# A change to a kernel

A Trainium2 kernel in raw Bass. Each change is traced through the code before it is run; then its result is given, and at the end why.

## The inputs

From the reference program:

~~~python
kernel_name = 'mk_conv_preact_d2_conv_nchw128_r2_3a5c0e'
~~~

The reference program's inputs, by name, type and shape:

~~~text
x: float32 [8, 64, 80, 80]
L0_conv_w_off: float32 [18, 64, 3, 3]
L0_conv_b_off: float32 [18]
L0_conv_w_conv: float32 [64, 64, 3, 3]
L0_conv_b_conv: float32 [64]
L1_conv_gamma: float32 [64]
L1_conv_beta: float32 [64]
L1_conv_w1: float32 [128, 64]
L1_conv_b1: float32 [128]
L1_conv_w2: float32 [64, 128]
L1_conv_b2: float32 [64]
~~~

## The kernel

This version passes the check below. Parts that the changes do not touch are left out, as marked.

~~~python
import itertools
from contextlib import ExitStack
import numpy as np
import concourse.bass as bass
from concourse import mybir
F32 = mybir.dt.float32
BF16 = mybir.dt.bfloat16
F16 = mybir.dt.float16
I32 = mybir.dt.int32
ALU = mybir.AluOpType
ACT = mybir.ActivationFunctionType
AX = mybir.AxisListType
N_IMG, C, H, W = 8, 64, 80, 80
PAIRS = N_IMG // 2
PX = H * W
P = 2 * C
TAPS = 9
GEN = 9
HID = 2 * C
WP = W + 2
HP = H + 2
BAND = 8
BANDS = H // BAND
LAST = PAIRS * BANDS
BPX = BAND * W
TILES = BPX // 128
NT = BANDS * TILES
ROWS = 4
CPX = ROWS * W
CHUNKS = H // ROWS
EPS = 1e-5
ENTRY = 2 * C
IMG_ENTRIES = W + PX
X0 = W + 1
SEG = 16
SPR = W // SEG
SLOTS = P // SEG
NSEG = H * SPR
AHEAD = 64
MAGIC = 12582912.0
STAT = 400
PIECES = 4
PIECE = PX // PIECES
PART = 4
LN_SHIFT = 2.0 ** 30
XBUFS = PAIRS
RING = 3
HALF_NT = NT // 2
ZRING = 3
_COLS = {}
# ... lines 51 to 56 left out
N_CONST = _n
def constants():
    c = np.zeros((P, N_CONST), np.float32)
    def put(name, a):
        c[:a.shape[0], _COLS[name][0]:_COLS[name][1]] = a
# ... lines 62 to 78 left out
    for name, part in (("hash_hi", code // 256 * 256), ("hash_lo", code % 256)):
        m = np.zeros((P, 32))
        m[k, k // C] = np.tile(part, 2)
# ... lines 82 to 85 left out
    put("iota", np.tile(np.arange(NSEG), (P, 1)))
    first = h[:, None] * W + np.arange(SPR) * SEG
    put("place", np.concatenate([first, first % W], 1))
    put("one", np.ones((P, 1)))
    put("order", h[:, None] * SPR + np.arange(SPR))
    j = np.arange(GEN)
    put("lower", np.tile((j[None, :] < j[:, None]).reshape(1, -1) * 1.0, (P, 1)))
    return c
class Chain:
    def __init__(self, eng, sem):
        self.eng, self.sem, self.n = eng, sem, 0
    def link(self, ins):
        ins.then_inc(self.sem, 1)
        self.n += 1
        self.eng.wait_ge(self.sem, self.n)
A_LEAD, D_LAG = 12, 14
NORM_IN = A_LEAD + 1
NORM_X1 = BANDS + 2
STAT_SLOTS = (-20, -18, -17, -15)
MAPS = D_LAG + BANDS
FIRST_SLOT, END_SLOT = -NORM_IN - 1, BANDS * (PAIRS - 1) + MAPS + 5
SHIFTS = [3 + 3 * (b % ZRING == 0 and b > 0) + 3 * (b % ZRING == ZRING - 1) + (b == 0) + (b == BANDS - 1) for b in range(BANDS)]
def shifts_before(i):
    return sum(SHIFTS[k % BANDS] for k in range(i))
def inside_all(i):
    return i if 0 <= i < LAST else None
def at_slot(s, offset):
    q, rest = divmod(s - offset, BANDS)
    return q if rest == 0 and 0 <= q < PAIRS else None
def program(nc, x_d, w_off_d, b_off_d, w_conv_d, b_conv_d, gamma_d, beta_d, w1_d, b1_d, w2_d, b2_d, const_d, tables, sums, kmap_d, out_d):
    with ExitStack() as ctx:
        def sb(name, shape, dt=F32):
            return ctx.enter_context(nc.sbuf_tensor(name, shape, dt))
        def sem(name):
            return ctx.enter_context(nc.semaphore(name))
        cst = sb("cst", [P, N_CONST])
        def const(name, rows=P):
            a, b = _COLS[name]
            return cst[0:rows, a:b]
        off_lhs = sb("off_lhs", [P, P])
        selz_h = sb("selz_h", [P, 12], F16)
        b_off_raw = sb("b_off_raw", [P, 2 * TAPS])
        conv_lhs = sb("conv_lhs", [P, 2, TAPS, C], F16)
        conv_scale = sb("conv_scale", [P, 4])
        ident_h = sb("ident_h", [P, P], F16)
        w1_dup = sb("w1_dup", [P, HID])
        w1_gain = sb("w1_gain", [P, 2, HID])
        w2_lhs = sb("w2_lhs", [HID, C])
        vec = sb("vec", [P, 8])
        b_conv, gamma, beta, b1, b2, b_both = (vec[:, k:k + 1] for k in range(6))
        grid_b = sb("grid_b", [P, NT, 2])
        hash_lhs = sb("hash_lhs", [P, 2, 32], BF16)
        blk_bf = sb("blk_bf", [P, 32], BF16)
        xb = [sb(f"xb{k}", [P, X0 + PX + 2 * W]) for k in range(XBUFS)]
        g_band = sb("g_band", [P, BPX])
        d_band = sb("d_band", [P, 2, BPX])
        m_band = sb("m_band", [96, BPX])
        e_band = sb("e_band", [P, 2, BPX])
        hid = sb("hid", [P, 2, 2, CPX])
        tok = sb("tok", [P, TILES, 2, C])
        zband = sb("zband", [P, BAND, WP], F16)
        zmoved = sb("zmoved", [P, (ZRING * BAND + 2) * W], F16)
        zeros_h = sb("zeros_h", [P, W], F16)
        zero_rows = sb("zero_rows", [W, C])
        gat = sb("gat", [P, 2, TILES, 2, 2 * ENTRY])
        idx_i = sb("idx_i", [P, NT, 2], I32)
        wgt = sb("wgt", [P, NT * 2, 4])
        wsplit = sb("wsplit", [P, TILES, 2, 2, C], F16)
        wring = sb("wring", [P, 2, RING * BAND + 2, WP], F16)
        xd = sb("xd", [P, 42, 42])
        up = sb("up", [P, BAND, 42])
        hsum = up[:].rearrange("p h w -> p (h w)")[:, 0:BAND * (W // 2)]
        s_band = sb("s_band", [P, BPX], BF16)
        q_band = sb("q_band", [P, BPX], BF16)
        raw = xb[PAIRS - 1]
        at = 0
        w_off_raw = raw[:, at:at + 2 * TAPS * TAPS]
        at += 2 * TAPS * TAPS
        conv_raw = raw[:, at:at + C * TAPS]
        at += C * TAPS
        conv_dup = raw[0:C, at:at + 2 * C * TAPS]
        at += 2 * C * TAPS
        w1_raw = raw[:, at:at + 2 * C].rearrange("p (a c) -> p a c", a=2)
        at += 2 * C
        w2_raw = raw[0:C, at:at + HID]
        stats = sb("stats", [P, CHUNKS * 6])
        stats_a = sb("stats_a", [P, 16 * 6])
# ... lines 173 to 212 left out
        def windows(dy):
            return bass.AP(patch[:].tensor, patch[:, 0, dy, 0:1].offset,
                           [list(patch[:].ap[0]), [1, 3], [3 * (SEG + 2), SLOTS], [1, SEG]])
        def split_pixels(t):
            return t.rearrange("p j (s w) -> p j s w", s=SLOTS)
        def band_of(buf, b):
            return buf[:, X0 + b * BPX:X0 + (b + 1) * BPX]
        def chunk_of(buf, b, k):
            return buf[:, X0 + (2 * b + k) * CPX:X0 + (2 * b + k + 1) * CPX]
        ps = ctx.enter_context(nc.psum_tensor("ps", [P, 8, 512], F32))
        flat = ps[:, :, :].rearrange("p b n -> p (b n)")
        TURN, CONV, TWO, FFN, SMALL = 0, 2, 4, 6, 7
        c_in = sem("c_in"); w_in = sem("w_in")
        setup_dve = sem("setup_dve"); setup_pe = sem("setup_pe"); ready = sem("ready")
        pool_zero = sem("pool_zero"); table_zero = sem("table_zero")
        x_in = [[sem(f"x_in{j}{k}") for k in range(PIECES)] for j in range(XBUFS)]
        dve = sem("dve"); act_own = sem("act_own")
        grp_in = sem("grp_in"); grp_out = sem("grp_out"); grp_in_a = sem("grp_in_a"); grp_out_a = sem("grp_out_a")
        ln_in = sem("ln_in"); ln_out = sem("ln_out"); ln_in_a = sem("ln_in_a"); ln_out_a = sem("ln_out_a")
        norm_a = sem("norm_a"); norm_b = sem("norm_b"); gain_ok = sem("gain_ok"); gain_ps = sem("gain_ps"); bias_ok = sem("bias_ok")
        g_ok = sem("g_ok")
        z_ps = sem("z_ps"); z_high = sem("z_high"); z_sb = sem("z_sb")
        t_ps = sem("t_ps"); tok_ok = sem("tok_ok")
        tok_out = sem("tok_out")
        z_shift = sem("z_shift")
        off_ps = sem("off_ps"); pos_ok = sem("pos_ok"); idx_ok = sem("idx_ok")
        gat_in = [sem(f"gat_in{k}") for k in range(2)]
        corners_ok = sem("corners_ok"); high_ok = sem("high_ok"); wtok_ok = sem("wtok_ok")
        w_ps = sem("w_ps"); w_sb = sem("w_sb")
        conv_ps = sem("conv_ps"); x1_ok = sem("x1_ok")
        d_ok = sem("d_ok"); feat_ok = sem("feat_ok"); e_ok = sem("e_ok")
        m_ps = sem("m_ps"); m_sb = sem("m_sb")
        m_out = sem("m_out")
        maps_in = sem("maps_in")
        sm_pe = sem("sm_pe"); sm_dve = sem("sm_dve")
        lst_ok = sem("lst_ok"); kmap_ok = sem("kmap_ok"); kmap_out = sem("kmap_out"); counts_in = sem("counts_in")
        r_act = sem("r_act"); r_dve = sem("r_dve"); r_pe = sem("r_pe"); r_own = sem("r_own"); ln_r = sem("ln_r")
        r_done = sem("r_done"); y_fix = sem("y_fix"); pair_done = sem("pair_done")
        h_ps = sem("h_ps"); h_sb = sem("h_sb"); f_ps = sem("f_ps")
        y_ok = sem("y_ok")
        y_out = [sem(f"y_out{k}") for k in range(2)]
        block = ctx.enter_context(nc.Block())
        def pair_rows(q, u):
            return BANDS // 2 * (q + 1)
        @block.sync
        def _(sp):
# ... lines 259 to 282 left out
                    sp.dma_start(tables[q][a + PX:a + PX + W, C:2 * C], zero_rows[:, :]).then_inc(table_zero, 16)
            load_x(1)
            load_x(2)
            def store_tokens(i):
                q, b = divmod(i, BANDS)
                sp.wait_ge(tok_ok, AHEAD + i + 1)
                for im in range(2):
                    for dy in range(2):
                        first = im * IMG_ENTRIES + W - dy * W + b * BPX
                        sp.dma_start(tables[q][first:first + BPX, dy * C:(dy + 1) * C].rearrange("(t p) c -> p t c", p=P),
                                     tok[:, :, im, :]).then_inc(tok_out, 16)
            def shift_taps(i):
                b = i % BANDS
                at = 1 + BAND * (b % ZRING)
                copies = [(at, 0, BAND)]
                if b % ZRING == 0 and b > 0:
                    copies.append((1 + BAND * ZRING, 0, 1))
                if b % ZRING == ZRING - 1:
                    copies.append((0, BAND - 1, 1))
                sp.wait_ge(z_sb, AHEAD + i + 1)
                sp.wait_ge(off_ps, AHEAD + (i if b == 0 else i - 1))
                for to, first, rows in copies:
                    for dx in range(3):
                        sp.dma_start(zmoved[dx:P - 16:PART, to * W:(to + rows) * W].rearrange("p (h w) -> p h w", w=W),
                                     zband[dx:P - 16:PART, first:first + rows, dx:dx + W]).then_inc(z_shift, 16)
                if b == 0:
                    sp.dma_start(zmoved[0:P - 16, 0:W], zeros_h[0:P - 16, :]).then_inc(z_shift, 16)
                if b == BANDS - 1:
                    sp.dma_start(zmoved[0:P - 16, (at + BAND) * W:(at + BAND + 1) * W], zeros_h[0:P - 16, :]).then_inc(z_shift, 16)
            def store_sums(i):
                q, b = divmod(i, BANDS)
                sp.wait_ge(m_sb, AHEAD + 2 * i + 2)
                if b == 0 and q:
                    sp.wait_ge(maps_in, 16 * 4 * q)
                for k in (2, 1, 0):
                    sp.dma_start(sums[k][:, b * BPX:(b + 1) * BPX], m_band[32 * k:32 * k + 2, :]).then_inc(m_out, 16)
            def store_y(i):
                q, b = divmod(i, BANDS)
                u = i % 2
                sp.wait_ge(y_ok, AHEAD + 2 * i + 2)
                sp.dma_start(out_d[q][:, b * BPX:(b + 1) * BPX], e_band[:, u]).then_inc(y_out[u], 16)
            def load_maps(q):
                sp.wait_ge(m_out, AHEAD + 16 * 3 * BANDS * (q + 1))
                for kind in range(3):
                    sp.dma_start(maps[:, kind], sums[kind].rearrange("i (h w) -> h i w", w=W)).then_inc(maps_in, 16)
# ... lines 328 to 331 left out
            def special(q):
                sp.wait_ge(lst_ok, q + 1)
                runs_here = sp.value_load(runs[0:1, 0:1], min_val=1, max_val=NSEG // SLOTS)
                before = sp.value_load(runs[0:1, 1:2], min_val=0, max_val=NSEG // SLOTS * PAIRS)
                sp.wait_ge(kmap_out, 16 * (q + 1))
                with sp.Fori(0, runs_here) as i:
                    for slot in range(SLOTS):
                        px = sp.value_load(lst[0:1, bass.ds(i * SLOTS + slot, 1)], min_val=0, max_val=PX - SEG)
                        if slot == 0:
                            sp.wait_ge(r_done, AHEAD + before + i)
                        sp.dma_start(counts_b[slot * SEG:(slot + 1) * SEG, :], kmap_d[bass.ds(px, SEG), :]).then_inc(counts_in, 16)
            for s in range(FIRST_SLOT, END_SLOT):
                a, m = inside_all(s + A_LEAD), inside_all(s - D_LAG)
                if s == 0:
                    sp.wait_ge(ready, 3)
# ... lines 347 to 349 left out
                if at_slot(s, MAPS + 3) is not None:
                    store_counts(at_slot(s, MAPS + 3))
                if a is not None and a % BANDS == 1:
                    shift_taps(a - 1)
                if a is not None:
                    store_tokens(a)
                if m is not None:
                    store_sums(m)
                    store_y(m)
                if a is not None and a % BANDS > 0:
                    shift_taps(a)
                if at_slot(s, MAPS + 4) is not None:
                    special(at_slot(s, MAPS + 4))
        @block.gpsimd
        def _(pool):
            for counter in (d_ok, z_ps, t_ps, wtok_ok, z_sb, z_high, tok_ok, w_sb, w_ps, x1_ok, m_ps, m_sb, feat_ok, h_sb, f_ps, y_ok, e_ok,
                            r_done, conv_ps, off_ps, tok_out, m_out, z_shift, *y_out):
                pool.sem_inc(counter, AHEAD)
            nc.gpsimd.memset(zero_rows[:, :], 0.0).then_inc(pool_zero, 1)
            nc.gpsimd.memset(zeros_h[:, :], 0.0).then_inc(pool_zero, 1)
            nc.gpsimd.memset(zband[:], 0.0).then_inc(pool_zero, 1)
            nc.gpsimd.memset(zmoved[:, :], 0.0).then_inc(pool_zero, 1)
            nc.gpsimd.memset(wring[:], 0.0).then_inc(pool_zero, 1)
            nc.gpsimd.memset(patch[:], 0.0).then_inc(pool_zero, 1)
            for k in range(PAIRS):
                if k == PAIRS - 1:
                    pool.wait_ge(ready, 3)
                nc.gpsimd.memset(xb[k][:, 0:X0], 0.0).then_inc(pool_zero, 1)
                nc.gpsimd.memset(xb[k][:, X0 + PX:], 0.0).then_inc(pool_zero, 1)
            pool.wait_ge(table_zero, 16 * 4 * PAIRS)
            for n in range(LAST):
                q, b, u = n // BANDS, n % BANDS, n % 2
                if b == 0:
                    pool.wait_ge(tok_out, AHEAD + 16 * 4 * BANDS * (q + 1))
                if b % 5 == 0:
                    pool.wait_ge(idx_ok, 2 * q + b // 5 + 1)
# ... lines 386 to 392 left out
        def _(act):
# ... lines 394 to 403 left out
                act.wait_ge(norm_a, q + 1)
                act.wait_ge(z_ps, AHEAD + i)
                act.wait_ge(t_ps, AHEAD + i)
                nc.scalar.activation(g_band[:, :], band_of(xb[q], b), ACT.Identity,
                                     bias=sa[:, 8:9], scale=sa[:, 7:8]).then_inc(g_ok, 1)
            def tokens(i):
                act.wait_ge(t_ps, AHEAD + i + 1)
                act.wait_ge(tok_out, AHEAD + 16 * 4 * i)
                nc.scalar.activation(tok[:].rearrange("p t i c -> p (t i c)"), flat[:, TURN * 512:TURN * 512 + BPX],
                                     ACT.Copy).then_inc(tok_ok, 1)
            def partial_sums(i):
                act.wait_ge(z_ps, AHEAD + i + 1)
                act.wait_ge(z_shift, AHEAD + 16 * shifts_before(i))
                nc.scalar.activation(zband[:, :, 1:1 + W], ps[:, TWO:TWO + 2, 0:CPX].rearrange("p k (r w) -> p k r w", w=W),
                                     ACT.Copy).then_inc(z_high, 1)
            def high_part(n):
                u = n % 2
                act.wait_ge(corners_ok, n + 1)
                act.wait_ge(w_ps, AHEAD + n)
                nc.scalar.activation(wsplit[:, :, :, 0, :].rearrange("p t i c -> p (t i) c"),
                                     gat[:, u].rearrange("p t i (k c) -> p (t i) k c", k=2)[:, :, 0, 0:C],
                                     ACT.Copy).then_inc(high_ok, 1)
            def to_ring(n):
                b, at = n % BANDS, 1 + BAND * (n % RING)
                act.wait_ge(w_ps, AHEAD + n + 1)
                act.wait_ge(conv_ps, AHEAD + 2 * (n - 2))
                act.wait_ge(w_sb, AHEAD + n)
                image = flat[:, TURN * 512:TURN * 512 + BPX].bitcast(F16).rearrange("p (i h w) -> p i h w", i=2, w=W)
                if n % RING == 0 and b > 0:
                    nc.scalar.activation(wring[:, :, 0, 1:1 + W], wring[:, :, RING * BAND, 1:1 + W], ACT.Copy)
                    nc.scalar.activation(wring[:, :, RING * BAND + 1, 1:1 + W], image[:, :, 0, :], ACT.Copy)
                nc.scalar.activation(wring[:, :, at:at + BAND, 1:1 + W], image, ACT.Copy).then_inc(w_sb, 1)
            def features(i):
                q, b = divmod(i, BANDS)
# ... lines 438 to 446 left out
            def pixel_sums(i, k):
                act.wait_ge(m_ps, AHEAD + 2 * i + k + 1)
                if k == 0:
                    act.wait_ge(m_out, AHEAD + 16 * 3 * i)
                nc.scalar.activation(m_band[:, k * CPX:(k + 1) * CPX], ps[0:96, SMALL, 0:CPX], ACT.Copy).then_inc(m_sb, 1)
            def relu(i, k):
                q = i // BANDS
# ... lines 454 to 459 left out
            def own_term(i):
# ... lines 461 to 463 left out
                act.wait_ge(x1_ok, AHEAD + i + 1)
                act.wait_ge(y_out[u], AHEAD + 16 * (i // 2))
                nc.scalar.activation(e_band[:, u, :], band_of(xb[q], b), ACT.Identity,
                                     bias=sv[:, 24:25], scale=sv[:, 23:24]).then_inc(e_ok, 1)
            def special(q):
                x, sv = xb[q], svs[:, q % 2]
                act.wait_ge(lst_ok, q + 1)
                act.wait_ge(pool_zero, 6 + 2 * PAIRS)
                for u in range(2):
                    act.wait_ge(y_out[u], AHEAD + 16 * pair_rows(q, u))
                runs_here = act.value_load(runs[0:1, 0:1], min_val=1, max_val=NSEG // SLOTS)
                before = act.value_load(runs[0:1, 1:2], min_val=0, max_val=NSEG // SLOTS * PAIRS)
                with act.Fori(0, runs_here) as i:
                    batch = before + i
                    px = []
                    for slot in range(SLOTS):
                        px.append(act.value_load(lst[0:1, bass.ds(i * SLOTS + slot, 1)], min_val=0, max_val=PX - SEG))
                        if slot == 0:
                            act.wait_ge(r_done, AHEAD + before + i)
                        act.wait_ge(lst_ok, q + 1)
                        ins = nc.scalar.activation(patch[:, slot], x[:, bass.ds(px[slot] + X0 - W - 1, 3 * W)].rearrange(
                            "p (r w) -> p r w", w=W)[:, :, 0:SEG + 2], ACT.Identity, bias=sv[:, 8:9], scale=sv[:, 7:8])
                    ins.then_inc(r_act, 1)
                    act.wait_ge(r_dve, batch * 6 + 1)
                    for dy in range(3):
                        ins = nc.scalar.activation(split_pixels(gsq[:, 3 * dy:3 * dy + 3]), windows(dy), ACT.Square)
                    ins.then_inc(r_act, 1)
                    act.wait_ge(r_dve, batch * 6 + 3)
                    nc.scalar.activation(rn[:, 1], rn[:, 0], ACT.Ln, scale=LN_SHIFT).then_inc(ln_r, 1)
                    act.wait_ge(ln_r, batch + 1)
                    nc.scalar.activation(rn[:, 2], rn[:, 1], ACT.Exp, scale=-0.5).then_inc(r_act, 1)
                    act.wait_ge(r_dve, batch * 6 + 4)
                    nc.scalar.activation(sel[:, 0], sim[:, :, :], ACT.Exp).then_inc(r_act, 1)
                    act.wait_ge(r_pe, batch * 4 + 3)
                    for im in range(2):
                        ins = nc.scalar.activation(hid_sp[:, im, :], ps[:, im, 0:P], ACT.Relu, bias=b1)
                    ins.then_inc(r_act, 1)
                    act.wait_ge(r_done, AHEAD + batch + 1)
                    for slot in range(SLOTS):
                        act.dma_start(out_d[q][:, bass.ds(px[slot], SEG)], y_sp[:, slot * SEG:(slot + 1) * SEG]).then_inc(y_fix, 16)
# ... lines 504 to 537 left out
        def _(v):
# ... lines 539 to 546 left out
            v.wait_ge(setup_dve, 5)
            def next_stats(q, first, end):
                for n in range(first, end):
                    v.wait_ge(x_in[q][(n * STAT) // PIECE], 16)
                    ins = nc.vector.bn_stats(stats_a[:, n * 6:(n + 1) * 6], xb[q][:, X0 + n * STAT:X0 + (n + 1) * STAT])
                if end == 16:
                    link(ins)
# ... lines 554 to 566 left out
            def input_norm_begin(q):
                link(nc.vector.bn_aggr(sa[:, 0:2], stats_a[:, :]))
                nc.vector.tensor_copy(sa[:, 18:20], sa[:, 0:2]).then_inc(grp_in_a, 1)
# ... lines 570 to 605 left out
                    ins = nc.vector.tensor_scalar(dup[:, :, a, :], conv_raw[0:C, :].rearrange("p (c t) -> p t c", t=TAPS),
                                                  conv_scale[0:C, 3:4], None, ALU.mult)
                ins.then_inc(ready, 1)
                v.wait_ge(setup_pe, 3)
                turned = flat[:, 0:TAPS * C]
                link(nc.vector.tensor_copy(conv_lhs[:, 0].rearrange("p t c -> p (t c)"), turned))
                link(nc.vector.tensor_tensor(conv_lhs[:, 1].rearrange("p t c -> p (t c)"), turned,
                                             conv_lhs[:, 0].rearrange("p t c -> p (t c)"), ALU.subtract))
                link(nc.vector.tensor_copy(w1_dup[:, :], ps[:, 3, 0:P]))
                nc.vector.tensor_copy(w2_lhs[:, :], ps[:, 2, 0:C]).then_inc(ready, 1)
            def low_sums(i):
                v.wait_ge(z_high, AHEAD + i + 1)
                low = zband[C:P, :, 1:1 + W].rearrange("p (k r) w -> p k r w", k=2)
                nc.vector.tensor_tensor(low, ps[C:P, TWO:TWO + 2, 0:CPX].rearrange("p k (r w) -> p k r w", w=W), low,
                                        ALU.subtract).then_inc(z_sb, 1)
            def positions(i):
                b = i % BANDS
                t0 = b % (BANDS // 2) * TILES
                v.wait_ge(off_ps, AHEAD + i + 1)
                offs = ps[:, FFN, 0:4 * TILES].rearrange("p (t i o) -> p t i o", i=2, o=2)
                for im in range(2):
                    ins = nc.vector.scalar_tensor_tensor(
                        out=pos[:, 2 * t0:2 * (t0 + TILES), :].rearrange("p (t i) o -> p t i o", i=2)[:, :, im], in0=offs[:, :, im],
                        scalar=1.0 / TAPS, in1=grid_b[:, b * TILES:(b + 1) * TILES, :], op0=ALU.mult, op1=ALU.add)
                ins.then_inc(pos_ok, 1)
                v.wait_ge(pos_ok, i + 1)
            def indices(q, half):
                t0 = half * HALF_NT
                link(nc.vector.tensor_scalar(pos[:], pos[:], 1.0, 0.5 * (W - 1), ALU.add, ALU.mult))
                link(nc.vector.tensor_scalar(cell[:], pos[:], -0.5, 0.0, ALU.add, ALU.max))
                link(nc.vector.tensor_scalar(cell[:], cell[:], float(W - 2), MAGIC, ALU.min, ALU.add))
                link(nc.vector.tensor_scalar(cell[:], cell[:], MAGIC, None, ALU.subtract))
                link(nc.vector.tensor_tensor(tent[:, 0], pos[:], cell[:], ALU.subtract))
                link(nc.vector.tensor_scalar(tent[:, 1], tent[:, 0], 1.0, None, ALU.subtract))
                tf = tent[:].rearrange("p a t o -> p (a t o)")
                link(nc.vector.scalar_tensor_tensor(out=tf, in0=tf, scalar=-1.0, in1=tf, op0=ALU.mult, op1=ALU.min))
                link(nc.vector.tensor_scalar(tent[:], tent[:], 1.0, 0.0, ALU.add, ALU.max))
                link(nc.vector.tensor_scalar(ent[:], cell[:, :, 1], float(W), None, ALU.mult))
                link(nc.vector.tensor_tensor(ent[:], ent[:], cell[:, :, 0], ALU.add))
                for im in range(2):
                    link(nc.vector.tensor_scalar(idx_i[:, t0:t0 + HALF_NT, im], ent[:].rearrange("p (t i) -> p t i", i=2)[:, :, im],
                                                 float(im * IMG_ENTRIES + W), None, ALU.add))
                for dx in range(2):
                    for dy in range(2):
                        ins = nc.vector.tensor_tensor(wgt[:, 2 * t0:2 * (t0 + HALF_NT), 2 * dx + dy], tent[:, dx, :, 0], tent[:, dy, :, 1],
                                                      ALU.mult)
                        if dx + dy < 2:
                            link(ins)
                ins.then_inc(idx_ok, 1)
                v.wait_ge(idx_ok, 2 * q + half + 1)
            def weighted(n, half):
                u, b = n % 2, n % BANDS
                if half == 0:
                    v.wait_ge(gat_in[u], 16 * 2 * TILES * (n // 2 + 1))
                g = gat[:, u].rearrange("p t i (k c) -> p (t i k) c", c=C)[:, 4 * TILES * half:4 * TILES * (half + 1)]
                at = b * 2 * TILES + TILES * half
                wb = wgt[:, at:at + TILES, :].rearrange("p t k -> p (t k)").unsqueeze(2).broadcast_to([P, 4 * TILES, C])
                return nc.vector.tensor_tensor(g, g, wb, ALU.mult)
            def add_columns(n):
                g2 = gat[:, n % 2].rearrange("p t i (k c) -> p (t i) k c", k=2)
                return nc.vector.tensor_tensor(g2[:, :, 0, :], g2[:, :, 0, :], g2[:, :, 1, :], ALU.add)
            def add_rows(n):
                g2 = gat[:, n % 2].rearrange("p t i (k c) -> p (t i) k c", k=2)
                nc.vector.tensor_tensor(g2[:, :, 0, 0:C], g2[:, :, 0, 0:C], g2[:, :, 0, C:2 * C], ALU.add).then_inc(corners_ok, 1)
# ... lines 670 to 675 left out
            def residual(n):
                q, b = n // BANDS, n % BANDS
                v.wait_ge(conv_ps, AHEAD + 2 * n + 2)
                for k in range(PIECES):
                    v.wait_ge(x_in[q][k], 16)
# ... lines 681 to 746 left out
            def output(i, k):
# ... lines 748 to 750 left out
                y = e_band[:, u, k * CPX:(k + 1) * CPX]
                nc.vector.tensor_tensor(y, ps[:, FFN, 0:CPX], y, ALU.add).then_inc(y_ok, 1)
            def extremes(q):
                v.wait_ge(maps_in, 16 * 4 * (q + 1))
# ... lines 755 to 762 left out
            def counts(q):
                v.wait_ge(sm_pe, 5 * q + 2)
                df = maps[:, 0]
                link(nc.vector.tensor_copy(mm[:, 6:10], ps[0:H, SMALL, 0:4]))
                link(nc.vector.tensor_tensor(mm[:, 10:12], mm[:, 6:8], mm[:, 8:10], ALU.add))
                link(nc.vector.tensor_scalar(mm[:, 10:12], mm[:, 10:12], 1e-8, None, ALU.add))
                link(nc.vector.reciprocal(mm[:, 10:12], mm[:, 10:12]))
                for im in range(2):
                    link(nc.vector.tensor_scalar(fl[:, 0, im], df[:, im], mm[:, 8 + im:9 + im], mm[:, 10 + im:11 + im],
                                                 ALU.add, ALU.mult))
                link(nc.vector.tensor_tensor(fl[:, 0], fl[:, 0], fl[:, 0], ALU.mult))
                link(nc.vector.tensor_tensor(fl[:, 0], fl[:, 0], fl[:, 0], ALU.mult))
                link(nc.vector.tensor_scalar(kmap[:], fl[:, 0], -0.9, 15.0 / (1.0 - 0.9 + 1e-8), ALU.add, ALU.mult))
                link(nc.vector.tensor_scalar(kmap[:], kmap[:], MAGIC, MAGIC, ALU.add, ALU.subtract))
                link(nc.vector.tensor_scalar(kmap[:], kmap[:], 0.0, None, ALU.max))
                link(nc.vector.tensor_scalar(fl[:, 0], fl[:, 0], 0.9, None, ALU.is_gt))
                link(nc.vector.tensor_tensor(kmap[:], kmap[:], fl[:, 0], ALU.mult))
                nc.vector.tensor_scalar(kmap[:], kmap[:], 1.0, float(GEN), ALU.add, ALU.min).then_inc(kmap_ok, 1)
                v.wait_ge(kmap_ok, q + 1)
# ... lines 782 to 819 left out
            def listed(q):
                v.wait_ge(sm_pe, 5 * q + 5)
                link(nc.vector.tensor_copy(lst_fb[:, :], ps[0:1, SMALL, 0:NSEG]))
                link(nc.vector.tensor_copy(lst[:, :], lst_fb[:, :]))
                link(nc.vector.tensor_reduce(cum[:, 1:2], ps[0:1, TWO, 0:SPR], AX.X, ALU.add))
                link(nc.vector.tensor_scalar(cum[:, 1:2], cum[:, 1:2], (SLOTS - 1) / 2, 1.0 / SLOTS, ALU.add, ALU.mult))
                link(nc.vector.tensor_scalar(cum[:, 1:2], cum[:, 1:2], MAGIC, MAGIC, ALU.add, ALU.subtract))
                link(nc.vector.tensor_scalar(cum[:, 1:2], cum[:, 1:2], 1.0, None, ALU.max))
                link(nc.vector.tensor_copy(runs[:, 0:1], cum[:, 1:2]))
                link(nc.vector.tensor_copy(runs[:, 1:2], cum[:, 0:1]))
                nc.vector.tensor_tensor(cum[:, 0:1], cum[:, 0:1], cum[:, 1:2], ALU.add).then_inc(lst_ok, 1)
                v.wait_ge(lst_ok, q + 1)
            def special(q):
# ... lines 833 to 835 left out
                with v.Fori(0, runs_here) as i:
                    batch = before + i
                    LINKS = 29
# ... lines 839 to 904 left out
                    v.wait_ge(r_pe, batch * 4 + 2)
                    for dy, bank in enumerate((0, 1, TWO)):
                        ins = nc.vector.tensor_tensor(split_pixels(prod[:, 3 * dy:3 * dy + 3, :]),
                                                      split_pixels(ps[:, bank, 0:3 * P].rearrange("p (j w) -> p j w", w=P)), windows(dy),
# ... lines 909 to 917 left out
                        ins = nc.vector.scalar_tensor_tensor(out=agg[:, 1, part], in0=x[:, bass.ds(starts[slot] + X0, SEG)], scalar=b_both,
                                                             in1=agg[:, 0, part], op0=ALU.add, op1=ALU.add)
                    rlink(ins)
                    assert k_own[0] == LINKS, k_own
                    v.wait_ge(r_pe, batch * 4 + 4)
                    nc.vector.tensor_tensor(y_sp[:, :], ps[:, TWO, 0:P], agg[:, 1], ALU.add).then_inc(r_done, 1)
                    v.wait_ge(y_fix, (batch + 1) * (16 * SLOTS))
                nc.vector.memset(done_mark[:, 0:1], 0.0).then_inc(pair_done, 1)
            next_stats(0, 0, 16)
            setup_offsets()
            for s in range(FIRST_SLOT, END_SLOT):
                n, a, m, r = inside_all(s), inside_all(s + A_LEAD), inside_all(s - D_LAG), inside_all(s - 2)
                m1, i = inside_all(s + 1 - D_LAG), inside_all(s + A_LEAD - 2)
                norm, norm_in = at_slot(s, NORM_X1), at_slot(s, -NORM_IN)
                if at_slot(s, MAPS + 2) is not None:
                    counts(at_slot(s, MAPS + 2))
                if at_slot(s, MAPS + 4) is not None:
                    ranked(at_slot(s, MAPS + 4))
                if n is not None:
                    link(weighted(n, 0))
                    link(weighted(n, 1))
                if i is not None:
                    positions(i)
                if n is not None:
                    link(add_columns(n))
                    add_rows(n)
                if r is not None:
                    residual(r)
                if norm is not None:
                    variance(svs[:, norm % 2], SMALL, grp_out, ln_in, norm + 1)
                if norm_in is not None:
                    variance(sa, SMALL, grp_out_a, ln_in_a, norm_in + 1)
                if at_slot(s, NORM_X1 + 1) is not None:
                    norm_bias(at_slot(s, NORM_X1 + 1))
                if at_slot(s, MAPS + 1) is not None:
# ... lines 953 to 957 left out
                if m is not None:
                    output(m, 0)
                if m1 is not None:
                    if m1 % BANDS == 0:
                        downsample(m1)
                    if m1 % BANDS < BANDS - 1:
                        downsample(m1 + 1)
                    difference(m1)
                if norm is not None:
                    norm_scale(norm)
# ... lines 968 to 978 left out
                    norm_gain(norm)
                if s == -8:
                    late_setup()
                if at_slot(s, MAPS) is not None:
                    extremes(at_slot(s, MAPS))
                if at_slot(s, MAPS + 2) is not None:
                    marks(at_slot(s, MAPS + 2))
                for k, offset in enumerate(STAT_SLOTS):
                    if at_slot(s, offset) is not None and at_slot(s, offset) > 0:
                        next_stats(at_slot(s, offset), 4 * k, 4 * k + 4)
                if at_slot(s, -NORM_IN - 1) is not None:
                    input_norm_begin(at_slot(s, -NORM_IN - 1))
                if i is not None and i % 5 == 4:
                    indices(i // BANDS, i % BANDS // 5)
                if at_slot(s, MAPS + 4) is not None:
                    listed(at_slot(s, MAPS + 4))
                    special(at_slot(s, MAPS + 4))
        @block.tensor
        def _(pe):
            pe.wait_ge(c_in, 16)
            ident = const("ident")
            pe.wait_ge(ready, 1)
            read = {TURN: None, TWO: None, FFN: None, SMALL: None}
            def take(bank):
                if read[bank]:
                    pe.wait_ge(*read[bank])
# ... lines 1005 to 1029 left out
            def partial_sums(i):
                pe.wait_ge(g_ok, i + 1)
                take(TWO)
                for k in range(2):
                    ins = nc.tensor.matmul(ps[:, TWO + k, 0:CPX], off_lhs[:, :], g_band[:, k * CPX:(k + 1) * CPX],
                                           start=True, stop=True)
                ins.then_inc(z_ps, 1)
                read[TWO] = (z_sb, AHEAD + i + 1)
            def tokens(i):
                pe.wait_ge(g_ok, i + 1)
                take(TURN)
                for t in range(TILES):
                    ins = nc.tensor.transpose(ps[:, TURN + t // 4, (t % 4) * P:(t % 4 + 1) * P], g_band[:, t * P:(t + 1) * P], ident)
                ins.then_inc(t_ps, 1)
                read[TURN] = (tok_ok, AHEAD + i + 1)
            def offsets(i):
                b = i % BANDS
                pe.wait_ge(z_shift, AHEAD + 16 * shifts_before(i + 1 if b == BANDS - 1 else i + 2))
                take(FFN)
                for n in range(TILES):
                    for dy in range(3):
                        at = (b % ZRING * BAND + dy) * W + n * P
                        ins = nc.tensor.matmul(ps[:, FFN, 4 * n:4 * n + 4], zmoved[:, at:at + P], selz_h[:, 4 * dy:4 * dy + 4],
                                               start=(dy == 0), stop=(dy == 2))
                ins.then_inc(off_ps, 1)
                read[FFN] = (pos_ok, i + 1)
            def turn_back(n):
                pe.wait_ge(wtok_ok, AHEAD + n + 1)
                take(TURN)
                for im in range(2):
                    for t in range(TILES):
                        k = im * TILES + t
                        ins = nc.tensor.transpose(flat[:, TURN * 512 + k * C:TURN * 512 + (k + 1) * C].bitcast(F16),
                                                  wsplit[:, t, im].rearrange("p a c -> p (a c)"), ident_h[:, :])
                ins.then_inc(w_ps, 1)
                read[TURN] = (w_sb, AHEAD + n + 1)
            def convolve(n, k):
                b = n % BANDS
                first = 1 + BAND * (n % RING) + k * ROWS
                if k == 1 and b < BANDS - 1:
                    pe.wait_ge(w_sb, AHEAD + n + 2)
                else:
                    pe.wait_ge(w_sb, AHEAD + n + 1)
                if k == 0:
                    pe.wait_ge(x1_ok, AHEAD + n)
                order = (4, 0, 1, 2, 3, 5, 6, 7, 8)
                for a in range(2):
                    for t in order:
                        dy, dx = t // 3, t % 3
                        lo = 1 if b == 0 and k == 0 and dy == 0 else 0
                        hi = ROWS - 1 if b == BANDS - 1 and k == 1 and dy == 2 else ROWS
                        for im in range(2):
                            ins = nc.tensor.matmul(ps[im * C:(im + 1) * C, CONV + k, lo * W:hi * W], conv_lhs[:, a, t, :],
                                                   wring[:, im, first - 1 + dy + lo:first - 1 + dy + hi, dx:dx + W],
                                                   start=(a == 0 and t == order[0]), stop=(a == 1 and t == order[-1]))
                ins.then_inc(conv_ps, 1)
            def hidden(i, k):
                q, b = divmod(i, BANDS)
                pe.wait_ge(gain_ok, q + 1)
                pe.wait_ge(x1_ok, AHEAD + i + 1)
                take(TWO)
                for im in range(2):
                    a = slice(im * C, (im + 1) * C)
                    ins = nc.tensor.matmul(ps[:, TWO + im, 0:CPX], w1_gain[a, q % 2, :], chunk_of(xb[q], b, k)[a, :], start=True, stop=True)
                ins.then_inc(h_ps, 1)
                read[TWO] = (h_sb, AHEAD + 2 * i + k + 1)
            def second(i, k):
                pe.wait_ge(h_sb, AHEAD + 2 * i + k + 1)
                take(FFN)
                for im in range(2):
                    ins = nc.tensor.matmul(ps[im * C:(im + 1) * C, FFN, 0:CPX], w2_lhs[:, :], hid[:, k, im, :], start=True, stop=True)
                ins.then_inc(f_ps, 1)
                read[FFN] = (y_ok, AHEAD + 2 * i + k + 1)
            def pixel_sums(i, k):
                u = i % 2
                pe.wait_ge(feat_ok, AHEAD + i + 1)
                take(SMALL)
                part = slice(k * CPX, (k + 1) * CPX)
                nc.tensor.matmul(ps[0:32, SMALL, 0:CPX], const("blk"), d_band[:, u, part], start=True, stop=True)
                for j in range(2):
                    nc.tensor.matmul(ps[32:64, SMALL, 0:CPX], hash_lhs[:, j, :], s_band[:, part], start=(j == 0), stop=(j == 1))
                nc.tensor.matmul(ps[64:96, SMALL, 0:CPX], blk_bf[:, :], q_band[:, part], start=True, stop=True).then_inc(m_ps, 1)
                read[SMALL] = (m_sb, AHEAD + 2 * i + k + 1)
            def small_step(q, step):
                pe.wait_ge(sm_dve, 5 * q + step)
                take(SMALL)
                if step == 1:
                    nc.tensor.transpose(ps[0:4, SMALL, 0:H], mm[:, 0:4], const("ident", H)[:, 0:H]).then_inc(sm_pe, 1)
                    read[SMALL] = (sm_dve, 5 * q + 2)
                elif step == 2:
                    nc.tensor.matmul(ps[0:H, SMALL, 0:4], ones4[:, :], diag[:, 0:4], start=True, stop=True).then_inc(sm_pe, 1)
                    read[SMALL] = (kmap_ok, q + 1)
                elif step == 3:
                    nc.tensor.matmul(ps[0:H, SMALL, 0:SPR], const("ident", H)[:, 0:H], seg[:, 0], start=True, stop=False)
                    nc.tensor.matmul(ps[0:H, SMALL, 0:SPR], const("pair", H), seg[:, 1], start=False, stop=True).then_inc(sm_pe, 1)
                    read[SMALL] = (sm_dve, 5 * q + 4)
                elif step == 4:
                    nc.tensor.matmul(ps[0:H, SMALL, 0:SPR], const("tri", H), seg[:, 2], start=True, stop=True)
                    nc.tensor.matmul(ps[0:H, SMALL, SPR:2 * SPR], const("one", H).broadcast_to([H, H]), seg[:, 2],
                                     start=True, stop=True).then_inc(sm_pe, 1)
                    read[SMALL] = (sm_dve, 5 * q + 5)
                elif step == 5:
                    take(TWO)
                    for part, bank in ((0, SMALL), (1, TWO + 1)):
                        for n in range(SPR):
                            nc.tensor.matmul(ps[:, bank, 0:NSEG], place[:, part, n:n + 1].broadcast_to([H, P]), hot[:, n, :],
                                             start=(n == 0), stop=(n == SPR - 1))
                    nc.tensor.matmul(ps[0:1, TWO, 0:SPR], const("one", H), seg[:, 2], start=True, stop=True).then_inc(sm_pe, 1)
            def special(q):
                take(TURN)
                take(FFN)
                pe.wait_ge(lst_ok, q + 1)
                runs_here = pe.value_load(runs[0:1, 0:1], min_val=1, max_val=NSEG // SLOTS)
                before = pe.value_load(runs[0:1, 1:2], min_val=0, max_val=NSEG // SLOTS * PAIRS)
                with pe.Fori(0, runs_here) as i:
                    batch = before + i
                    pe.wait_ge(r_act, batch * 5 + 2)
                    pe.wait_ge(r_dve, batch * 6 + 2)
                    pe.wait_ge(lst_ok, q + 1)
                    for j in range(GEN):
                        nc.tensor.matmul(ps[:, FFN, 2 * j:2 * j + 2], prod[:, j, :], const("blk")[:, 0:2], start=True, stop=True)
                    for j in range(GEN):
                        ins = nc.tensor.matmul(ps[:, FFN, 2 * GEN + 2 * j:2 * GEN + 2 * j + 2], gsq[:, j, :],
                                               const("blk")[:, 0:2], start=True, stop=True)
                    ins.then_inc(r_pe, 1)
                    pe.wait_ge(r_dve, batch * 6 + 5)
                    pe.wait_ge(lst_ok, q + 1)
                    for j in range(GEN):
                        ins = nc.tensor.matmul(ps[:, (0, 1, TWO)[j // 3], (j % 3) * P:(j % 3 + 1) * P],
                                               wrep[:, j].rearrange("p i c -> p (i c)"), ident, start=True, stop=True)
                    ins.then_inc(r_pe, 1)
                    pe.wait_ge(r_dve, batch * 6 + 6)
                    pe.wait_ge(lst_ok, q + 1)
                    for im in range(2):
                        a = slice(im * C, (im + 1) * C)
                        ins = nc.tensor.matmul(ps[:, im, 0:P], w1_dup[a, :], agg[a, 0, :], start=True, stop=True)
                    ins.then_inc(r_pe, 1)
                    pe.wait_ge(r_act, batch * 5 + 5)
                    pe.wait_ge(lst_ok, q + 1)
                    for im in range(2):
                        ins = nc.tensor.matmul(ps[im * C:(im + 1) * C, TWO, 0:P], w2_lhs[:, :], hid_sp[:, im, :], start=True, stop=True)
                    ins.then_inc(r_pe, 1)
                    pe.wait_ge(r_done, AHEAD + batch + 1)
            for s in range(FIRST_SLOT, END_SLOT):
                n, c1, c0 = inside_all(s), inside_all(s - 2), inside_all(s - 1)
                a, m, i = inside_all(s + A_LEAD), inside_all(s - D_LAG), inside_all(s + A_LEAD - 2)
                norm, norm_in = at_slot(s, NORM_X1), at_slot(s, -NORM_IN)
                if m is not None:
                    hidden(m, 0)
                if i is not None:
                    offsets(i)
                if m is not None:
                    pixel_sums(m, 0)
                if c1 is not None:
                    convolve(c1, 1)
                if norm is not None:
                    group_mean(svs[:, norm % 2], grp_in, grp_out, norm + 1, ln_in, 2 * norm + 1)
                if norm_in is not None:
                    group_mean(sa, grp_in_a, grp_out_a, norm_in + 1, ln_in_a, norm_in + 1)
                if at_slot(s, NORM_X1 + 1) is not None:
                    gain_bias(at_slot(s, NORM_X1 + 1))
                if at_slot(s, MAPS + 1) is not None:
                    small_step(at_slot(s, MAPS + 1), 1)
# ... lines 1193 to 1197 left out
                if a is not None:
                    tokens(a)
                if m is not None:
                    pixel_sums(m, 1)
                if a is not None:
                    partial_sums(a)
                if n is not None:
                    turn_back(n)
                if m is not None:
                    second(m, 1)
                if c0 is not None:
                    convolve(c0, 0)
                if at_slot(s, MAPS + 1) is not None:
                    small_step(at_slot(s, MAPS + 1), 2)
                if at_slot(s, MAPS + 3) is not None:
                    small_step(at_slot(s, MAPS + 3), 4)
                if s == -8:
                    late_setup()
                if at_slot(s, MAPS + 4) is not None:
                    small_step(at_slot(s, MAPS + 4), 5)
                    special(at_slot(s, MAPS + 4))
_INS = ["x", "L0_conv_w_off", "L0_conv_b_off", "L0_conv_w_conv", "L0_conv_b_conv", "L1_conv_gamma", "L1_conv_beta",
        "L1_conv_w1", "L1_conv_b1", "L1_conv_w2", "L1_conv_b2"]
def kernel(**inputs):
    import concourse.bacc as bacc
    from concourse.bass_utils import run_bass_kernel_spmd as run
    nc = bacc.Bacc("TRN2", target_bir_lowering=False, num_devices=1)
    arrays, args = {}, []
    for name in _INS:
        a = np.ascontiguousarray(inputs[name])
        if name == "x":
            a = a.reshape(PAIRS, P, PX)
        arrays[name] = a
        args.append(nc.dram_tensor(name, a.shape, F32, kind="ExternalInput").ap())
    arrays["consts"] = constants()
    args.append(nc.dram_tensor("consts", (P, N_CONST), F32, kind="ExternalInput").ap())
    args.append([nc.dram_tensor(f"table{q}", (2 * IMG_ENTRIES, ENTRY), F32).ap() for q in range(PAIRS)])
    args.append(nc.dram_tensor("sums", (3, 2, PX), F32).ap())
    args.append(nc.dram_tensor("kmap_d", (PX, 2), F32).ap())
    out = nc.dram_tensor("y", (PAIRS, P, PX), F32, kind="ExternalOutput").ap()
    program(nc, *args, out)
    r = run(nc, [arrays], core_ids=[0])
    return r.results[0]["y"].reshape(N_IMG, C, H, W)
~~~

## The check

Each version is built for the chip and then run in the instruction-level simulator with its race detector on. The run must end, and the outputs must be finite and agree with the reference within bounds. A version can fail by a data race, a semaphore race, a deadlock, NaN or inf, wrong values, a read of memory that it has not written, or a refusal by the build. The simulator fills memory that was never written with NaN and refuses most reads of bytes that still belong to an earlier tile.

## Change 1, to the kernel above

~~~diff
--- before.py
+++ after.py
@@ -105,8 +105,8 @@
 MAPS = D_LAG + BANDS
 FIRST_SLOT, END_SLOT = -NORM_IN - 1, BANDS * (PAIRS - 1) + MAPS + 5
 SHIFTS = [3 + 3 * (b % ZRING == 0 and b > 0) + 3 * (b % ZRING == ZRING - 1) + (b == 0) + (b == BANDS - 1) for b in range(BANDS)]
-def shifts_before(i):
-    return sum(SHIFTS[k % BANDS] for k in range(i))
+def shifts_before(i, u):
+    return sum(SHIFTS[k % BANDS] for k in range(i) if k % 2 == u)
 def inside_all(i):
     return i if 0 <= i < LAST else None
 def at_slot(s, offset):
@@ -143,7 +143,7 @@
         e_band = sb("e_band", [P, 2, BPX])
         hid = sb("hid", [P, 2, 2, CPX])
         tok = sb("tok", [P, TILES, 2, C])
-        zband = sb("zband", [P, BAND, WP], F16)
+        zband = sb("zband", [P, 2, BAND, WP], F16)
         zmoved = sb("zmoved", [P, (ZRING * BAND + 2) * W], F16)
         zeros_h = sb("zeros_h", [P, W], F16)
         zero_rows = sb("zero_rows", [W, C])
@@ -234,7 +234,7 @@
         z_ps = sem("z_ps"); z_high = sem("z_high"); z_sb = sem("z_sb")
         t_ps = sem("t_ps"); tok_ok = sem("tok_ok")
         tok_out = sem("tok_out")
-        z_shift = sem("z_shift")
+        z_shift = [sem(f"z_shift{k}") for k in range(2)]
         off_ps = sem("off_ps"); pos_ok = sem("pos_ok"); idx_ok = sem("idx_ok")
         gat_in = [sem(f"gat_in{k}") for k in range(2)]
         corners_ok = sem("corners_ok"); high_ok = sem("high_ok"); wtok_ok = sem("wtok_ok")
@@ -292,7 +292,7 @@
                         sp.dma_start(tables[q][first:first + BPX, dy * C:(dy + 1) * C].rearrange("(t p) c -> p t c", p=P),
                                      tok[:, :, im, :]).then_inc(tok_out, 16)
             def shift_taps(i):
-                b = i % BANDS
+                b, u = i % BANDS, i % 2
                 at = 1 + BAND * (b % ZRING)
                 copies = [(at, 0, BAND)]
                 if b % ZRING == 0 and b > 0:
@@ -304,11 +304,11 @@
                 for to, first, rows in copies:
                     for dx in range(3):
                         sp.dma_start(zmoved[dx:P - 16:PART, to * W:(to + rows) * W].rearrange("p (h w) -> p h w", w=W),
-                                     zband[dx:P - 16:PART, first:first + rows, dx:dx + W]).then_inc(z_shift, 16)
+                                     zband[dx:P - 16:PART, u, first:first + rows, dx:dx + W]).then_inc(z_shift[u], 16)
                 if b == 0:
-                    sp.dma_start(zmoved[0:P - 16, 0:W], zeros_h[0:P - 16, :]).then_inc(z_shift, 16)
+                    sp.dma_start(zmoved[0:P - 16, 0:W], zeros_h[0:P - 16, :]).then_inc(z_shift[u], 16)
                 if b == BANDS - 1:
-                    sp.dma_start(zmoved[0:P - 16, (at + BAND) * W:(at + BAND + 1) * W], zeros_h[0:P - 16, :]).then_inc(z_shift, 16)
+                    sp.dma_start(zmoved[0:P - 16, (at + BAND) * W:(at + BAND + 1) * W], zeros_h[0:P - 16, :]).then_inc(z_shift[u], 16)
             def store_sums(i):
                 q, b = divmod(i, BANDS)
                 sp.wait_ge(m_sb, AHEAD + 2 * i + 2)
@@ -363,7 +363,7 @@
         @block.gpsimd
         def _(pool):
             for counter in (d_ok, z_ps, t_ps, wtok_ok, z_sb, z_high, tok_ok, w_sb, w_ps, x1_ok, m_ps, m_sb, feat_ok, h_sb, f_ps, y_ok, e_ok,
-                            r_done, conv_ps, off_ps, tok_out, m_out, z_shift, *y_out):
+                            r_done, conv_ps, off_ps, tok_out, m_out, *z_shift, *y_out):
                 pool.sem_inc(counter, AHEAD)
             nc.gpsimd.memset(zero_rows[:, :], 0.0).then_inc(pool_zero, 1)
             nc.gpsimd.memset(zeros_h[:, :], 0.0).then_inc(pool_zero, 1)
@@ -413,8 +413,9 @@
                                      ACT.Copy).then_inc(tok_ok, 1)
             def partial_sums(i):
                 act.wait_ge(z_ps, AHEAD + i + 1)
-                act.wait_ge(z_shift, AHEAD + 16 * shifts_before(i))
-                nc.scalar.activation(zband[:, :, 1:1 + W], ps[:, TWO:TWO + 2, 0:CPX].rearrange("p k (r w) -> p k r w", w=W),
+                act.wait_ge(z_shift[i % 2], AHEAD + 16 * shifts_before(i, i % 2))
+                act.wait_ge(z_sb, AHEAD + i)
+                nc.scalar.activation(zband[:, i % 2, :, 1:1 + W], ps[:, TWO:TWO + 2, 0:CPX].rearrange("p k (r w) -> p k r w", w=W),
                                      ACT.Copy).then_inc(z_high, 1)
             def high_part(n):
                 u = n % 2
@@ -615,7 +616,7 @@
                 nc.vector.tensor_copy(w2_lhs[:, :], ps[:, 2, 0:C]).then_inc(ready, 1)
             def low_sums(i):
                 v.wait_ge(z_high, AHEAD + i + 1)
-                low = zband[C:P, :, 1:1 + W].rearrange("p (k r) w -> p k r w", k=2)
+                low = zband[C:P, i % 2, :, 1:1 + W].rearrange("p (k r) w -> p k r w", k=2)
                 nc.vector.tensor_tensor(low, ps[C:P, TWO:TWO + 2, 0:CPX].rearrange("p k (r w) -> p k r w", w=W), low,
                                         ALU.subtract).then_inc(z_sb, 1)
             def positions(i):
@@ -927,7 +928,7 @@
             setup_offsets()
             for s in range(FIRST_SLOT, END_SLOT):
                 n, a, m, r = inside_all(s), inside_all(s + A_LEAD), inside_all(s - D_LAG), inside_all(s - 2)
-                m1, i = inside_all(s + 1 - D_LAG), inside_all(s + A_LEAD - 2)
+                m1, i1 = inside_all(s + 1 - D_LAG), inside_all(s + A_LEAD - 3)
                 norm, norm_in = at_slot(s, NORM_X1), at_slot(s, -NORM_IN)
                 if at_slot(s, MAPS + 2) is not None:
                     counts(at_slot(s, MAPS + 2))
@@ -936,8 +937,8 @@
                 if n is not None:
                     link(weighted(n, 0))
                     link(weighted(n, 1))
-                if i is not None:
-                    positions(i)
+                if i1 is not None:
+                    positions(i1)
                 if n is not None:
                     link(add_columns(n))
                     add_rows(n)
@@ -988,8 +989,8 @@
                         next_stats(at_slot(s, offset), 4 * k, 4 * k + 4)
                 if at_slot(s, -NORM_IN - 1) is not None:
                     input_norm_begin(at_slot(s, -NORM_IN - 1))
-                if i is not None and i % 5 == 4:
-                    indices(i // BANDS, i % BANDS // 5)
+                if i1 is not None and i1 % 5 == 4:
+                    indices(i1 // BANDS, i1 % BANDS // 5)
                 if at_slot(s, MAPS + 4) is not None:
                     listed(at_slot(s, MAPS + 4))
                     special(at_slot(s, MAPS + 4))
@@ -1044,7 +1045,8 @@
                 read[TURN] = (tok_ok, AHEAD + i + 1)
             def offsets(i):
                 b = i % BANDS
-                pe.wait_ge(z_shift, AHEAD + 16 * shifts_before(i + 1 if b == BANDS - 1 else i + 2))
+                for u in range(2):
+                    pe.wait_ge(z_shift[u], AHEAD + 16 * shifts_before(i + 1 if b == BANDS - 1 else i + 2, u))
                 take(FFN)
                 for n in range(TILES):
                     for dy in range(3):
@@ -1176,8 +1178,6 @@
                 norm, norm_in = at_slot(s, NORM_X1), at_slot(s, -NORM_IN)
                 if m is not None:
                     hidden(m, 0)
-                if i is not None:
-                    offsets(i)
                 if m is not None:
                     pixel_sums(m, 0)
                 if c1 is not None:
@@ -1207,6 +1207,8 @@
                     second(m, 1)
                 if c0 is not None:
                     convolve(c0, 0)
+                if i is not None:
+                    offsets(i)
                 if at_slot(s, MAPS + 1) is not None:
                     small_step(at_slot(s, MAPS + 1), 2)
                 if at_slot(s, MAPS + 3) is not None:
~~~

### Trace

1. The diff, hunk by hunk.
- `shifts_before(i, u)` counts only the bands of parity u.
- `zband` becomes `[P, 2, BAND, WP]` in F16. Growth is 8·82·2 = 1312 bytes per partition.
- `z_shift` becomes two semaphores.
- `shift_taps` reads `zband[.., u, ..]` and increments `z_shift[u]`.
- Pool raises both `z_shift` counters by AHEAD.
- ACT `partial_sums` waits on `z_shift[i % 2]` and, newly, on `z_sb >= AHEAD + i`. It writes `zband[:, i % 2]`.
- DVE `low_sums` uses plane `i % 2`.
- DVE `positions` and `indices` run on `i1 = s + A_LEAD - 3`, one slot later than before.
- PE `offsets` waits on both `z_shift` counters. Its call moves from the second place in the slot to just after `convolve(c0, 0)`. It still uses `i = s + A_LEAD - 2` and bank FFN = 6.

2. Is the new plane zeroed before the shift copies read its border columns 0 and 81? `nc.gpsimd.memset(zband[:], 0.0)` covers the whole tensor, both planes. ACT writes columns 1 to 80 of plane `i % 2`, and DVE rewrites partitions 64 to 127 of the same plane. The first trip, i = 0, writes plane 0, and `shift_taps(0)` reads plane 0 after `z_sb >= AHEAD + 1`. The names and planes agree. The ScalarE and VectorE operands stay SBUF and PSUM views with at most three free dimensions.

3. Can ACT overwrite a plane that a copy still reads? For i = 12, ACT waits on `z_shift[0]` for all even shifts below 12, so through `shift_taps(10)`. Plane 0 was last read by band 10. The total asked for is everything issued on that semaphore so far, because `shift_taps(12)` needs `z_sb` of band 12. The write-after-read on the plane is covered.

4. Can `offsets(i)` meet its two waits through increments of a later shift? For i = 4 it wants every even shift below 6 (0, 2, 4) and every odd one (1, 3, 5). `shift_taps(6)` is held by `sp.wait_ge(off_ps, AHEAD + 5)`, which is `offsets(4)` itself. For i = 9 it wants shifts 0 to 9, and `shift_taps(10)`, having b = 0, waits for `off_ps >= AHEAD + 10`, again `offsets(9)`. No later increment can fill either count.

5. The added ACT wait `z_sb >= AHEAD + i` asks for `low_sums(i - 1)`. PE `partial_sums(i)` follows a TWO use in the same chain, and `z_ps` of band i already comes after the reads of bank TWO. The wait points backwards, to DVE work of an earlier band, so it creates no loop on the printed lines. The place where DVE calls `low_sums` is left out.

6. Does SP stall harmfully now that `offsets` is late in the slot? In slot s with a % 10 = 1, `shift_taps(a - 1)` waits for `off_ps >= AHEAD + a - 1`, which is `offsets(a - 2)`, at the end of PE's slot s. SP then holds back `store_tokens(a)`, `store_sums` and `store_y` of slot s. PE before that point needs `tok_out` through band a - 1, `m_out` through m - 1 and `y_out` through m - 2, all issued by SP in earlier slots. ACT `partial_sums(a)` needs only shift a - 2 after this diff. SP therefore waits without closing a loop here.

7. The later `indices`: half 0 of pair q has i1 = 10q + 4, slot 10q - 5; half 1 has slot 10q. `wgt` half 0 is last read by `weighted(10(q-1) + 4)` in slot 10q - 6, and half 1 in slot 10q - 1, both earlier on the DVE queue. The gather of n = 10q + 5 wants `idx_ok >= 2q + 2`, available at the end of slot 10q, well before DVE needs that gather in slot 10q + 5.

8. FFN handover in an ordinary slot. `offsets(i)` at the end of PE slot s sets `read[FFN] = (pos_ok, i + 1)`. `positions(i)` now runs in DVE slot s + 1, near its start. The next FFN user in slot s + 1 that the lines show is `second`, whose `take(FFN)` waits for `pos_ok >= i + 1`. DVE reaches that after `weighted(s + 1, ..)`, which depends on gathers and not on PE's `second` of slot s + 1. Ordinary slots hand the bank on.

9. Is there an FFN user in the same slot after the moved call? The PE slot ends with `small_step(at_slot(s, MAPS + 4), 5)` and `special(at_slot(s, MAPS + 4))`, and `special` begins with `take(TURN)` and `take(FFN)`. MAPS = 14 + 10 = 24, so q = 0 falls in slot 28. There `i = inside_all(28 + 12 - 2)` = 38, below LAST = 40, so `offsets(38)` is issued. It leaves `read[FFN] = (pos_ok, 39)`. `small_step` step 5 uses SMALL and TWO and does not change that entry. PE then waits for `pos_ok >= 39` before the loop of `special(0)`.

10. Who raises `pos_ok` to 39? Only `positions(38)`. On DVE slot 28 has `i1 = inside_all(28 + 12 - 3)` = 37, so it leaves `pos_ok` at 38. `positions(38)` lies in slot 29, after DVE's own `special(0)` at the end of slot 28. That body has `v.wait_ge(r_pe, batch * 4 + 2)`, with `runs` at least 1 because `listed` clamps it by `ALU.max` with 1.0. `r_pe` is incremented only inside PE's `special` on the printed lines, behind the blocked `take(FFN)`.

So PE waits for DVE slot 29, while DVE in slot 28 waits for PE. Before the diff `positions(38)` ran early in DVE slot 28, ahead of `special(0)`, so the same `take` was met.

11. Could a left-out line break this cycle? The left-out parts of DVE's `special` can add waits but cannot move `positions(i1)`, whose only call is printed. For q = 1 onward, slot 38 gives i = 48, outside, so only q = 0 has the cycle; it does not depend on timing.

12. Weighing: the double buffer, the split counters and the shifted `indices` hold on the printed lines. The fault is the one-slot gap between `offsets` and `positions` across `special(0)` in slot 28, which stops PE and DVE on every schedule. ACT then waits too, since its part of `special` needs `r_dve` and `r_pe`. No data race or wrong read was found ahead of it. The forecast is that the run stops in a deadlock.

Verdict before the run: it deadlocks (chance of passing: 3 in 100).

### Result

The version deadlocked.

~~~text
DeadlockException: Deadlock detected!
simulate(): machine quiescent with 7 timeline(s) still parked — deadlock:
  Core 0: DVE waits for PE, PE waits for DVE.
  The program has branches, so an instruction said to be still to come may never run.
  Core 0: DVE is stuck at I-7884 (TensorCopy, kernel.py:871): r_pe (Sem174) is 0 and must be >= 1. PE I-14690 (Matmult, kernel.py:1154) would add 1, but comes 29 instructions after I-14636, where PE is stuck; 15 more instructions would add to it.
  Core 0: PE is stuck at I-14636 (EventSemaphore, just before kernel.py:1144): pos_ok (Sem148) is 38 and must be >= 39. DVE I-8092 (TensorScalarPtr, kernel.py:628) would add 1, but comes 89 instructions after I-7884, where DVE is stuck; 1 more instruction would add to it.
  Core 0: SP is stuck at I-875 (DMACopy, kernel.py:318): m_sb (Sem163) is 94 and must be >= 96. ACT I-4267 (Activation, kernel.py:452) would add 1, but comes 23 instructions after I-4231, where ACT is stuck; 49 more instructions would add to it.
  Core 0: ACT is stuck at I-4231 (Activation, kernel.py:493): r_dve (Sem173) is 2 and must be >= 3. DVE I-7866 (TensorTensor, kernel.py:859) adds 1 on each pass of its loop, and DVE is stuck in that loop at I-7884; 23 more instructions would add to it.
  Core 0: PL is stuck at I-2641 (RegisterMove, just before kernel.py:389): wtok_ok (Sem154) is 93 and must be >= 94. DVE I-8104 (TensorTensor, kernel.py:676) would add 1, but comes 95 instructions after I-7884, where DVE is stuck; 10 more instructions would add to it.
~~~

## Trying a fix

Steps 9 and 10 found it: PE's FFN `take` in `special(0)` waits for `pos_ok` >= 39 at 38, while DVE, inside its own `special(0)`, waits for `r_pe` >= 1. In that slot, `offsets(38)` must follow PE's `special`.

~~~diff
--- before.py
+++ after.py
@@ -1208,5 +1208,5 @@
                 if c0 is not None:
                     convolve(c0, 0)
-                if i is not None:
+                if i is not None and at_slot(s, MAPS + 4) is None:
                     offsets(i)
                 if at_slot(s, MAPS + 1) is not None:
@@ -1219,4 +1219,6 @@
                     small_step(at_slot(s, MAPS + 4), 5)
                     special(at_slot(s, MAPS + 4))
+                    if i is not None:
+                        offsets(i)
 _INS = ["x", "L0_conv_w_off", "L0_conv_b_off", "L0_conv_w_conv", "L0_conv_b_conv", "L1_conv_gamma", "L1_conv_beta",
         "L1_conv_w1", "L1_conv_b1", "L1_conv_w2", "L1_conv_b2"]
~~~

In slot 28 the last FFN entry before `special(0)` becomes `y_ok` of `second(14, 1)`, as before the change, so DVE's output likely meets it before its own `special(0)`. `offsets(38)` follows the loop's last `r_done` wait, and `positions(38)` reads it in slot 29. `shift_taps(39)` needs only `offsets(37)`. No count or space changes. The remaining risk is a hidden fault in slots 29 onward or in a left-out line. Chance of passing: 90 in 100.

The patched version passed the check.

The pass confirms that the cycle is gone; the patched version was not run on a chip. The patch cures it and gives up issuing `offsets(38)` ahead of `special(0)`. "must follow" is too strong: DVE could run `positions(38)` before its own `special(0)` instead. "needs only `offsets(37)`" omits `sp.wait_ge(z_sb, AHEAD + i + 1)`. That `output(14, 1)` precedes DVE's `special(0)` was a guess at left-out lines.

## Why change 1 failed

Two in-order queues hold each other: the rule comes from the code and the message. Before the change PE's `second(14, 1)` came between `offsets(38)` and `special(0)`, so that `take(FFN)` found `(y_ok, AHEAD + 30)`. The waits are in the program itself, so a chip would hang too (not run); the Trainium skill, in Debugging Trainium Hangs, lists unsatisfiable semaphore waits as a cause.

The trace in hindsight. The reason that closes step 10 is loose: before the diff `second(14, 1)` had already replaced the `pos_ok` entry, so the `take(FFN)` of `special(0)` asked for `y_ok`. Steps 9 and 10 decided it. DVE in fact stopped at an earlier wait than the one quoted in step 10, at `r_pe >= 1` in left-out lines; the cycle is the same. Step 11's count also holds: slot 38 gives i = 48, outside LAST = 40.

Steps 5 and 8 rest partly on left-out lines: the calls of `low_sums` and of `second(i, 0)`. The patched version keeps the double buffer, the two `z_shift` counters and the late `indices`, and its pass settles those doubts for the simulator only.

To carry over. When a PSUM producer is moved later in a slot and its reader is moved one slot on, find every later user of that bank from the producer's new place on, including rare blocks such as `special`, and check that the reader does not sit behind a block that itself waits for that user.
